# A change to a kernel

A Trainium2 kernel in raw Bass. Each change is traced through the code before it is run; then its result is given, and at the end why.

## The inputs

From the reference program:

~~~python
kernel_name = 'mk_gps_d1_gnn_r32_877eb1'
~~~

The reference program's inputs, by name, type and shape:

~~~text
x: float32 [625, 768]
src: int32 [10625]
dst: int32 [10625]
L0_gnn_W1s: float32 [768, 768]
L0_gnn_b1s: float32 [768]
L0_gnn_W1d: float32 [768, 768]
L0_gnn_b1d: float32 [768]
L0_gnn_attn1: float32 [8, 96]
L0_gnn_ln1_w: float32 [768]
L0_gnn_ln1_b: float32 [768]
L0_gnn_Wos: float32 [768, 768]
L0_gnn_bos: float32 [768]
L0_gnn_Wod: float32 [768, 768]
L0_gnn_bod: float32 [768]
L0_gnn_attno: float32 [1, 768]
L0_gnn_lno_w: float32 [768]
L0_gnn_lno_b: float32 [768]
L0_mix_qkv_w: float32 [2304, 768]
L0_mix_qkv_b: float32 [2304]
L0_mix_proj_w: float32 [768, 768]
L0_mix_proj_b: float32 [768]
L0_mix_proj_mat: float32 [256, 64]
L0_ffn_gate_weight: float32 [8, 768]
L0_ffn_gate_bias: float32 [8]
L0_ffn_w1: float32 [8, 512, 768]
L0_ffn_w2: float32 [8, 768, 512]
L0_ffn_w3: float32 [8, 512, 768]
L0_ffn_sw1: float32 [512, 768]
L0_ffn_sw2: float32 [768, 512]
L0_ffn_sw3: float32 [512, 768]
~~~

## The kernel

This version passes the check below. Parts that the changes do not touch are left out, as marked.

~~~python
from contextlib import ExitStack
import concourse.bass as bass
from concourse import mybir
ACT = mybir.ActivationFunctionType
ALU = mybir.AluOpType
AX = mybir.AxisListType
F32 = mybir.dt.float32
F32R = mybir.dt.float32r
F16 = mybir.dt.float16
I32 = mybir.dt.int32
N = 625
P = 125
T = N // P
D = 768
KC = D // 128
HALF = D // 2
# ... lines 17 to 27 left out
PARTS = ((0, 112), (112, 125))
ROW_PARTS = (((0, 128),),) * 4 + (PARTS,)
HEADS1 = 8
DH1 = D // HEADS1
Z_HEADS = 5
DX = D + HEADS1
# ... lines 34 to 37 left out
ROUTED = EXPERTS - 1
CAP = 128
# ... lines 40 to 42 left out
TREE = N // 2
BL = CAP // 128
JOBS_MIN = -(-2 * N // CAP) // 2 * 2
JOBS = -(-((2 * N + ROUTED * (CAP - 1)) // CAP) // 2) * 2
NB = (JOBS + 2) * BL
# ... lines 48 to 53 left out
def build(nc, x, src, dst, W1s, b1s, W1d, b1d, attn1, ln1_w, ln1_b, Wos, bos, Wod, bod, attno, lno_w,
          lno_b, qkv_wT, qk_bcols, v_brow, proj_wT, proj_b, proj_matT, gate_wT, gate_bias, moe_w, out):
    ctx = ExitStack()
    with ctx:
        def sem(name):
            return ctx.enter_context(nc.semaphore(name))
        def sb(name, shape, dt, stack=ctx):
            return stack.enter_context(nc.sbuf_tensor(name, shape, dt))
        def zone(tensors):
            with ExitStack() as here:
                return [sb(name, shape, dt, here) for name, shape, dt in tensors]
        def dram(name, shape, dt=F32):
            return nc.dram_tensor(name, shape, dt, kind="Internal").ap()
        WL = [DX, D + 1]
        table_src = [dram(f"table_src{l}", (N, WL[l])) for l in range(2)]
        table_dst = [dram(f"table_dst{l}", (N + 1, WL[l])) for l in range(2)]
        HL = [HEADS1, 1]
        dense_logits = [dram(f"dense_logits{l}", (CELLS, HL[l])) for l in range(2)]
        xf_rows = dram("xf_rows", (N, D))
        y_rows = dram("y_rows", (2 * N + 128, D))
        ident = sb("ident", [128, 128], F32)
        iota_i = sb("iota_i", [128, TP], I32)
        iota_h = sb("iota_h", [128, TP], F16)
        edge_i = sb("edge_i", [ET, 2, EP], I32)
# ... lines 78 to 81 left out
        src_i = sb("src_i", [EP, ET], I32)
        dst_i = sb("dst_i", [EP, ET], I32)
        cell_i = sb("cell_i", [EP, ET], I32)
# ... lines 85 to 92 left out
        den = sb("den", [P, T, HEADS1], F32)
        rden = sb("rden", [P, T, HEADS1], F32)
        mix_rden = sb("mix_rden", [P, T, MH], F32)
        qk_bias = sb("qk_bias", [128, 2 * KC], F32)
        cw = sb("cw", [P, T, EXPERTS], F32)
        gate_s = sb("gate_s", [P, T, 8], F32)
        gate_k = sb("gate_k", [P, T, 8], F32)
        gate_r = sb("gate_r", [P, T, 8], F32)
        gate_t = sb("gate_t", [P, T, 8], F32)
        gate_g = sb("gate_g", [P, T, 4], F32)
        gate_b = sb("gate_b", [P, 8], F32)
        gate_w_raw = sb("gate_w_raw", [128, KC, 8], F32)
        gate_w_hi = sb("gate_w_hi", [128, KC, 8], F32R)
        gate_w_lo = sb("gate_w_lo", [128, KC, 8], F32R)
        ones_row = sb("ones_row", [1, P], F32)
        token_i = sb("token_i", [P, T, 2, 2], I32)
        token_f = sb("token_f", [P, T, 2, 2], F32)
        empty_i = sb("empty_i", [128, 1], I32)
        empty_f = sb("empty_f", [128, 1], F32)
        choice = sb("choice", [P, 3, T, 2], F32)
        block_hot = sb("block_hot", [P, 2 * T, NB], F32)
        empty_row = sb("empty_row", [128, NB], F32)
        place = sb("place", [P, T, 8], F32)
        step_f = sb("step_f", [P, T, 8], F32)
        routed = sb("routed", [P, T, 8], F32)
        numbers = sb("numbers", [P, 128], F32)
        job_count = sb("job_count", [P, 8], F32)
        job_end = sb("job_end", [P, 9], F32)
# ... lines 121 to 127 stand in the diff
        lower = sb("lower", [P, P], F32)
        ones = sb("ones", [P, P], F32)
        lst = sb("lst", [128, NB, 4], I32)
        gather_i = sb("gather_i", [128, BL], I32)
        scatter_i = sb("scatter_i", [128, BL], I32)
        counts, rows = zone([("counts", [P, T, N], F32), ("rows", [128, 4, D], F32)])
        (hid,) = zone([("hid", [128, 2, IC, TP], F32R)])
        hid_t, hid_rows, raw4, raw5, y_sb = zone([("hid_t", [128, 2, IC, CAP], F32R), ("hid_rows", [128, INTER], F32),
                                                   ("raw4", [128, PIECE], F32), ("raw5", [128, PIECE], F32), ("y_sb", [128, D], F32)])
        sb("zone_d", [128, T * N + 4 * D], F32)
        raw3, xg = zone([("raw3", [128, PIECE], F32), ("xg", [128, D], F32)])
        _, slot_hot, entries = zone([("under_hot", [128, PIECE], F32), ("slot_hot", [P, 2 * T, 128], F32), ("entries", [P, 2 * T, NB, 3], F32)])
        fs = sb("fs", [P, T, DX], F32)
        (wraw8,) = zone([("wraw8", [128, KC, HALF], F32)])
        xt = sb("xt", [128, T * D], F32)
        xt_v = xt[:, 0:KC * N].rearrange("p (k n) -> p k n", k=KC)
        x2 = xt[0:P, :].rearrange("p (t d) -> p t d", t=T)
        (at,) = zone([("at", [128, 2, KC, TP], F32R)])
        mix_qt, mix_kt, mix_v, mix_kp, mix_kv = zone([
            ("mix_qt", [128, 2, N], F32), ("mix_kt", [128, 2, N], F32), ("mix_v", [P, 2, T, 2, MD + 1], F32),
            ("mix_kp", [P, 2, T, MF], F32), ("mix_kv", [128, 2, 2, MD + 1], F32)])
        de, dl_b, dl_a, dl_c, _, dpt1, tree, elu_o_t, elu_m_t = zone([
            ("de", [P, DE_SLOTS, N], F32), ("dl_b", [128, N * 8], F32), ("dl_a", [128, N * 8], F32), ("dl_c", [128, N * 8], F32),
            ("under_raw", [P, 2 * KC * TP + 4 * KC * HALF + 2 * KC * HALF - DE_SLOTS * N - 3 * N * 8], F32), ("dpt", [P, 4 * N], F32),
            ("tree", [P, TREE * 8], F32), ("elu_o", [P, D], F32), ("elu_m", [P, D], F32)])
        dl1_all = (dl_a, dl_b, dl_c)
        dl1 = tuple(v[0:P, :] for v in dl1_all)
        (atg,) = zone([("atg", [128, 2, KC, CAP], F32R)])
        sb("zone_a", [128, 2 * KC * TP], F32)
        wp0, wp1, wraw0, wraw1, fd_stage = zone([
            ("wp0", [128, 2, KC, HALF], F32R), ("wp1", [128, 2, KC, HALF], F32R),
            ("wraw0", [128, KC, HALF], F32), ("wraw1", [128, KC, HALF], F32), ("fd_stage", [P, T, DX], F32)])
        ring_s, ring_d, hot_s, hot_d = zone([
            ("ring_s", [EP, G, DX], F32), ("ring_d", [EP, G, DX], F32),
            ("hot_s", [EP, G, TP], F16), ("hot_d", [EP, G, TP], F16)])
        _, mix_w, pmt, v_row, mix_out, mix_qp = zone([
            ("under_ring", [P, 2 * G * DX], F32), ("mix_w", [128, 2, KC, 3 * 128], F32),
            ("pmt", [128, MF], F32), ("v_row", [1, D], F32), ("mix_out", [P, T, MH, MD + 1], F32),
            ("mix_qp", [128, 2, 2, N], F32)])
        _, wraw9, wp8, wp9 = zone([
            ("under_ring2", [P, 2 * G * DX], F32), ("wraw9", [128, KC, HALF], F32),
            ("wp8", [128, 2, KC, HALF], F32R), ("wp9", [128, 2, KC, HALF], F32R)])
        wp, wraw = [wp0, wp1] * 4 + [wp8, wp9], [wraw0, wraw1] * 4 + [wraw8, wraw9]
        _, neg = zone([
            ("under_neg", [P, 6 * KC * HALF + T * DX], F32), ("neg", [128, NEG_W], F32)])
        dl2_all, dpt2, elu_o2, elu_m2 = zone([
            ("dl2", [128, T, N], F32), ("dpt2", [P, 4 * N], F32), ("elu_o2", [P, D], F32), ("elu_m2", [P, D], F32)])
        _, gnn, _, xf = zone([
            ("under_gnn", [P, 2 * G * DX], F32), ("gnn", [P, T, D], F32),
            ("under_xf", [P, 6 * 6 * INTER - 2 * G * DX - 2 * T * D], F32), ("xf", [P, T, D], F32)])
# ... lines 178 to 189 stand in the diff
        edge_f_ready, edge_tr_full, idx_ready = sem("edge_f_ready"), sem("edge_tr_full"), sem("idx_ready")
        mix_ones = sem("mix_ones")
        small_loaded = sem("small_loaded")
        rows_loaded = {name: sem("rows_" + name) for name in ("gat1", "ln1", "attn2", "gat2s", "gat2d", "ln2", "proj")}
        ln_var, ln_std, ln_done = sem("ln_var"), sem("ln_std"), sem("ln_done")
        tr_full, tr_hi, tr_lo = sem("tr_full"), sem("tr_hi"), sem("tr_lo")
        raw_loaded = [sem(f"raw_loaded{i}") for i in range(2)]
        w_hi, w_lo = sem("w_hi"), sem("w_lo")
        mm_full, mm_used = sem("mm_full"), sem("mm_used")
        src_written = [sem(f"src_written{l}") for l in range(2)]
        dst_written = [sem(f"dst_written{l}") for l in range(2)]
        pool_turn = sem("pool_turn")
        pool_const = sem("pool_const")
        neg_ready, filled = sem("neg_ready"), [sem(f"filled{l}") for l in range(2)]
        gathered = [sem(f"gathered{j}") for j in range(G)]
        ext_ready, att_scaled = sem("ext_ready"), sem("att_scaled")
        z_ready, mul_ready = [sem(f"z_ready{l}") for l in range(2)], [sem(f"mul_ready{l}") for l in range(2)]
        z_moved = sem("z_moved")
        edge_done = [sem(f"edge_done{l}") for l in range(2)]
        scattered = [sem(f"scattered{w}") for w in range(W)]
        hot_square, hot_d_ready = sem("hot_square"), sem("hot_d_ready")
        hot_ready, hot_used, counts_ready = sem("hot_ready"), sem("hot_used"), sem("counts_ready")
        dl_loaded = [[sem(f"dl_loaded{l}_{i}") for i in range((3, T)[l])] for l in range(2)]
        max_ready = [sem(f"max_ready{l}") for l in range(2)]
        exp_ready = [sem(f"exp_ready{l}") for l in range(2)]
        probs_ready = [sem(f"probs_ready{l}") for l in range(2)]
        pt_full = [sem(f"pt_full{l}") for l in range(2)]
        pt_copied = [sem(f"pt_copied{l}") for l in range(2)]
        agg_full = [sem(f"agg_full{l}") for l in range(2)]
        elu_min = [sem(f"elu_min{l}") for l in range(2)]
        elu_max = [sem(f"elu_max{l}") for l in range(2)]
        elu_exp = [sem(f"elu_exp{l}") for l in range(2)]
        out_ready = [sem(f"out_ready{l}") for l in range(2)]
        mixc_loaded = sem("mixc_loaded")
        mixw_loaded = [sem(f"mixw_loaded{i}") for i in range(2)]
        mix_full, mix_used = sem("mix_full"), sem("mix_used")
        mixr_done = sem("mixr_done")
        mixo_done = sem("mixo_done")
        xagain_loaded = sem("xagain_loaded")
        gate_full, gate_exp, gate_done = sem("gate_full"), sem("gate_exp"), sem("gate_done")
        gw_hi, gw_lo = sem("gw_hi"), sem("gw_lo")
        eraw_loaded = [sem(f"eraw_loaded{i}") for i in range(6)]
        dispatch_const, xf_stored = sem("dispatch_const"), sem("xf_stored")
        routed_ready, place_full, place_read = sem("routed_ready"), sem("place_full"), sem("place_read")
        jobs_ready, entries_ready, list_full, list_ready = (sem(n) for n in ("jobs_ready", "entries_ready", "list_full", "list_ready"))
        landed = sem("landed")
# ... lines 236 to 242 stand in the diff
            ("up_full", "silu_done", "hid_f", "hid_hi", "hid_lo"))
        down_full, down_used = sem("down_full"), sem("down_used")
        out_stored = sem("out_stored")
        step = sem("step")
        astep = sem("astep")
        def pt_psum(u):
            return ps[0:P, 2 * (u % 2):2 * (u % 2) + 2, :].rearrange("p a b -> p (a b)")[:, 512 - 4 * P:512 + P]
        z_ps = ps[:, 7, 0:Z_HEADS * DH1]
        att_ps = ps[:, 6:8, :].rearrange("p a b -> p (a b)")[:, 1024 - D:1024]
        def tr_psum(n, t):
            if n == 0:
                b = 2 * ((t + 2) % 4)
            elif n == 1:
                b = 6
            else:
                b = 2 * (t % 2) if n == 3 else 4
            return (ps[:, b:b + 2, :].rearrange("p a b -> p (a b)")[:, 512 - 4 * P:512 + 2 * P]
                    .rearrange("p (k n) -> p k n", k=KC))
        def first(g):
            return isinstance(g, int) and g == 0
        def jobs(eng, start, body, finish):
            start()
            for g in range(2):
                body(g)
            with eng.Fori(1, JOBS_MIN // 2) as m:
                for parity in range(2):
                    body(2 * m + parity)
            eng.wait_ge(jobs_ready, 1)
            count = eng.value_load(jobs_i[0:1, 0:1], min_val=JOBS_MIN, max_val=JOBS)
            with eng.Fori(JOBS_MIN // 2, JOBS // 2) as m:
# ... lines 273 to 275 left out
            finish(eng.value_load(jobs_i[0:1, 1:2], min_val=JOBS_MIN - 1, max_val=JOBS - 1))
        def tg_psum():
            return (ps[:, 2:4, :].rearrange("p a b -> p (a b)")[:, 1024 - D:1024]
# ... lines 279 to 286 left out
        cell_rows = [[dense_logits[l][t * P * N:(t * P + 128) * N, :].rearrange("(p s) h -> p (s h)", p=128) for t in range(T)]
# ... lines 288 to 299 left out
        def row(v):
            return v.rearrange("(a d) -> a d", a=1).to_broadcast([128, D])
        @block.sync
        def _(sp):
            for t in range(T):
                for a, b in ROW_PARTS[t]:
                    sp.dma_start(b1_all[a:b, t, :], x[t * P + a:t * P + b, :]).then_inc(x_loaded[t], 16)
# ... lines 307 to 320 left out
            sp.dma_start(gate_b[:, :], gate_bias.rearrange("(a d) -> a d", a=1).to_broadcast([P, 8])).then_inc(small_loaded, 16)
# ... lines 322 to 329 left out
            def store_table(l, n):
                table, rows_of, written = ((table_src[l], fs, src_written[l]), (table_dst[l], fd_stage, dst_written[l]))[n]
                for t in range(T):
# ... lines 333 to 336 left out
                    if n == 1 and t == 0:
                        sp.dma_start(table[N:N + 1, :], rows_of[0:1, 0, 0:WL[l]]).then_inc(written, 16)
            def load_logits(l):
# ... lines 340 to 344 left out
                for c in range(T):
                    if l == 1:
                        sp.dma_start(dl2_all[:, c, :], cell_rows[l][c]).then_inc(dl_loaded[l][c], 16)
# ... lines 348 to 407 left out
                    store_xf()
                if q >= 4:
                    sp.wait_ge(up_lo, q - 3)
                load_piece(ROUTED, q, q % 4)
            def load_pieces(g, qs):
                at_job = slice(g, g + 1) if isinstance(g, int) else bass.ds(g, 1)
                e = sp.value_load(job_expert[0:1, at_job], min_val=0, max_val=ROUTED)
                for q in qs:
                    if q >= 4:
                        if not first(g):
                            sp.wait_ge(w2_lo, 2 * g + q - 3)
                    elif not first(g):
                        sp.wait_ge(up_lo, 4 * g + q + 1)
                    elif q < 2:
                        sp.wait_ge(w2_lo, q + 1)
                    else:
                        sp.wait_ge(up_lo, q + 1)
                    load_piece(e, q, q)
            def load_job(g):
                load_pieces(g + 1, range(4))
                load_pieces(g, (4, 5))
            sp.wait_ge(jobs_ready, 1)
            load_pieces(0, range(4))
            sp.wait_ge(down_full, 10)
            load_job(0)
            with sp.Fori(1, JOBS_MIN) as g:
                load_job(g)
            count = sp.value_load(jobs_i[0:1, 0:1], min_val=JOBS_MIN, max_val=JOBS)
# ... lines 436 to 448 stand in the diff
        @block.gpsimd
        def _(pool):
            pool.memset(ident[:, :], 0.0).then_inc(const_ready, 1)
            pool.wait_ge(const_ready, 1)
            pool.affine_select(out=ident[:, :], in_=ident[:, :], compare_op=ALU.not_equal, fill=1.0, base=0,
                               pattern=[[-1, 128]], channel_multiplier=1).then_inc(const_ready, 1)
            pool.iota(iota_i[:, :], pattern=[[1, TP]], base=0, channel_multiplier=0).then_inc(const_ready, 1)
            pool.memset(eps_ln[:, :], LN_EPS).then_inc(const_ready, 1)
            pool.iota(edge_i[:, 0, :], pattern=[[1, EP]], base=0, channel_multiplier=0)
            pool.iota(edge_i[:, 1, :], pattern=[[0, EP]], base=N, channel_multiplier=0).then_inc(pads_ready, 1)
            pool.memset(neg[:, :], NEG).then_inc(neg_ready, 1)
            pool.memset(ones[:, :], 1.0)
            pool.memset(lower[:, :], 1.0).then_inc(pool_const, 1)
            pool.wait_ge(pool_const, 1)
            pool.iota(empty_i[:, :], pattern=[[0, 1]], base=2 * N + 1, channel_multiplier=1)
            pool.iota(token_i[:, :, :, 0], pattern=[[P, T], [0, 2]], base=0, channel_multiplier=1)
            pool.iota(token_i[:, :, :, 1], pattern=[[2 * P, T], [1, 2]], base=1, channel_multiplier=2).then_inc(dispatch_const, 1)
            pool.affine_select(out=lower[:, :], in_=lower[:, :], compare_op=ALU.is_gt, fill=0.0, base=0,
                               pattern=[[1, P]], channel_multiplier=-1).then_inc(dispatch_const, 1)
            def edges(l):
                def edge_rows(t):
                    return slice(0, EP if t < ET - 1 else LAST_ROWS)
                def gather_src(t):
                    j, p = t % G, edge_rows(t)
                    pool.indirect_dma_start(
                        out=ring_s[p, j, 0:WL[l]], out_offset=None, in_=table_src[l],
                        in_offset=bass.IndirectOffsetOnAxis(ap=src_i[p, t:t + 1], axis=0)).then_inc(gathered[j], 16)
                def gather_dst(t):
# ... lines 477 to 513 left out
            def scatter_rows(g):
                if not first(g):
                    pool.wait_ge(landed, 16 * g)
# ... lines 517 to 520 left out
                pool.indirect_dma_start(
                    out=y_rows, out_offset=bass.IndirectOffsetOnAxis(ap=scatter_i[:, 0:1], axis=0),
                    in_=y_sb[:, :], in_offset=None).then_inc(landed, 16)
# ... lines 524 to 539 left out
        def _(act):
            ticks = [0]
            def after(ins):
                ticks[0] += 1
                ins.then_inc(astep, 1)
                act.wait_ge(astep, ticks[0])
# ... lines 546 to 569 left out
            act.dma_start(cell_fill[0], neg[:, :].unsqueeze(1).to_broadcast([128, fills[0], NEG_W])).then_inc(filled[0], 16)
            weights_hi([1])
            weights_hi([2, 3])
            act.dma_start(cell_fill[1], neg[:, :].unsqueeze(1).to_broadcast([128, fills[1], NEG_W])).then_inc(filled[1], 16)
# ... lines 574 to 595 left out
            for c in range(T):
                act.copy(counts[:, c, 0:512], ps[0:P, c, :])
                b, o = (5, c * 113) if c < 4 else (6, 0)
                last = act.copy(counts[:, c, 512:N], ps[0:P, b, o:o + 113])
            last.then_inc(counts_ready, 1)
            def dense(l):
                H = HL[l]
                pt = dpt1 if l == 0 else dpt2
                def exps(u):
# ... lines 605 to 611 left out
                    else:
                        o = i = dl2[:, c, :]
                    act.activation(o, i, ACT.Exp, bias=mxv[:, c, h:h + 1]).then_inc(exp_ready[l], 1)
                def copy_probs(v):
# ... lines 616 to 619 left out
                    act.copy(pt[:, m * N:(m + 1) * N], pt_psum(v)).then_inc(pt_copied[l], 1)
# ... lines 621 to 755 left out
        def _(dve):
            ticks = [0]
            def after(ins):
                ticks[0] += 1
                ins.then_inc(step, 1)
                dve.wait_ge(step, ticks[0])
# ... lines 762 to 769 left out
            def normalise(t, src, dst):
                return dve.tensor_scalar(dst, src, mv[:, t, 0:1], rstd[:, t:t + 1], ALU.subtract, ALU.mult)
            def normalise_rows(t, v):
                after(dve.scalar_tensor_tensor(out=v, in0=v, scalar=mv[:, t, 0:1], in1=rows[0:P, 0, :],
                                               op0=ALU.subtract, op1=ALU.mult))
                return dve.scalar_tensor_tensor(out=v, in0=v, scalar=rstd[:, t:t + 1], in1=rows[0:P, 1, :],
                                                op0=ALU.mult, op1=ALU.add)
# ... lines 777 to 785 left out
            def products_out(q, dest, bias_row, name, attention=False, tiles=range(T)):
                h = q % 2
                dve.wait_ge(rows_loaded[name], 48 if name == "gat1" else 16)
                for t in tiles:
                    u = 5 * q + t
                    dve.wait_ge(mm_full, u + 1)
                    dve.tensor_tensor(dest[:, t, h * HALF:(h + 1) * HALF], ps[0:P, u % 4, 0:HALF],
                                      rows[0:P, bias_row, h * HALF:(h + 1) * HALF], ALU.add).then_inc(mm_used, 1)
                    if attention:
                        dve.wait_ge(mm_used, u + 1)
                        heads = HL[q // 4]
                        DH = D // heads
                        for a in range(heads * h // 2, heads * (h + 1) // 2):
                            part = slice(a * DH, (a + 1) * DH)
                            last = dve.tensor_tensor_reduce(elu_o_t[:, part], dest[:, t, part], rows[0:P, 2, part], 0.2, 0.0,
                                                            ALU.mult, ALU.add, dest[:, t, D + a:D + a + 1])
                        if h == 1:
                            last.then_inc(ext_ready, 1)
            for t in range(T + 3):
                if t < T:
                    dve.wait_ge(x_loaded[t], 16 * len(ROW_PARTS[t]))
# ... lines 807 to 831 left out
            dve.tensor_scalar(dst_bias[:, :], dst_f[:, :], -0.25, None, ALU.mult)
            dve.scalar_tensor_tensor(out=cell_i[:, :], in0=dst_f[:, :], scalar=float(N), in1=src_f[:, :],
                                     op0=ALU.mult, op1=ALU.add).then_inc(idx_ready, 1)
            dve.wait_ge(dispatch_const, 2)
            dve.tensor_copy(numbers[:, :], iota_i[0:P, 0:128])
# ... lines 837 to 843 left out
            def scale_attention(l):
                dve.wait_ge(ext_ready, (2 * l + 2) * T)
                dve.tensor_scalar((rows[:, 2, :], att_ps)[l], rows[:, 2, :], 0.8, None, ALU.mult).then_inc(att_scaled, 1)
            def landed_rows(l, t):
                dve.wait_ge(gathered[t % G], gathers(l, t))
            def edge_sum(l, t):
                j = t % G
                dve.tensor_tensor(ring_s[:, j, 0:WL[l]], ring_s[:, j, 0:WL[l]], ring_d[:, j, 0:WL[l]], ALU.add).then_inc(z_ready[l], 1)
            def edges_first():
                def hot(t):
                    if t >= G:
                        dve.wait_ge(hot_used, t - G + 1)
                    dve.tensor_scalar(hot_s[:, t % G, :], iota_h[:, :], src_f[:, t:t + 1], None, ALU.is_equal).then_inc(hot_ready, 1)
# ... lines 857 to 859 left out
                def summed(t):
                    landed_rows(0, t)
                    v = ring_s[:, t % G, Z:DX]
                    dve.tensor_tensor(v, v, ring_d[:, t % G, Z:DX], ALU.add)
                    dve.wait_ge(z_moved, t + 1)
                    dve.tensor_tensor(z_ps, z_ps, ring_s[:, t % G, 0:Z], ALU.add).then_inc(z_ready[0], 1)
                def weigh(t):
                    dve.wait_ge(z_ready[0], t + 1)
                    o = by_head(ring_d[:, t % G, :])
                    dve.scalar_tensor_tensor(out=o[:, 0:Z_HEADS, 0:DH1], in0=z_ps.rearrange("p (h d) -> p h d", d=DH1), scalar=0.0,
                                             in1=rows[:, 2, 0:Z].rearrange("p (h d) -> p h d", d=DH1), op0=ALU.max, op1=ALU.mult)
                    dve.scalar_tensor_tensor(out=o[:, Z_HEADS:HEADS1, 0:DH1],
                                             in0=ring_s[:, t % G, Z:D].rearrange("p (h d) -> p h d", d=DH1), scalar=0.0,
                                             in1=rows[:, 2, Z:D].rearrange("p (h d) -> p h d", d=DH1), op0=ALU.max, op1=ALU.mult)
                    dve.tensor_copy(o[:, :, DH1:DH1 + 1], ring_s[:, t % G, D:DX].unsqueeze(2)).then_inc(mul_ready[0], 1)
                def heads(t):
                    dve.wait_ge(mul_ready[0], t + 1)
                    dve.tensor_reduce(logits[:, t, :], by_head(ring_d[:, t % G, :]), AX.X, ALU.add).then_inc(edge_done[0], 1)
# ... lines 878 to 888 left out
            def edges_second():
                def weigh(t):
                    dve.wait_ge(z_ready[1], t + 1)
                    j = t % G
                    dve.scalar_tensor_tensor(out=ring_d[:, j, 0:D], in0=ring_s[:, j, 0:D], scalar=0.0, in1=att_ps,
                                             op0=ALU.max, op1=ALU.mult, accum_out=head_sum[:, t % 2, 0:1]).then_inc(mul_ready[1], 1)
                def total(t):
                    dve.wait_ge(mul_ready[1], t + 1)
                    dve.tensor_tensor(logits[:, t, 0:1], head_sum[:, t % 2, 0:1], ring_s[:, t % G, D:D + 1], ALU.add).then_inc(edge_done[1], 1)
# ... lines 898 to 912 left out
            def divide(t):
                dve.tensor_tensor(b1[:, t, :].rearrange("p (h d) -> p h d", d=MD), mix_out[:, t, :, 0:MD],
                                  mix_rden[:, t, :].unsqueeze(2).to_broadcast([P, MH, MD]), ALU.mult).then_inc(mixo_done, 1)
            def project(i):
# ... lines 917 to 927 left out
                elif i < PROJ_STEPS:
# ... lines 929 to 932 left out
                    dve.tensor_tensor(x2[:, t, q * HALF:(q + 1) * HALF], ps[0:P, u % 4, 0:HALF],
                                      b1[:, t, q * HALF:(q + 1) * HALF], ALU.add).then_inc(mm_used, 1)
            edges_first()
            def dense(l):
                H = HL[l]
                DH = D // H
                elu_o, elu_m = elu_o_t[:, :], elu_m_t[:, :]
                def maxima(c):
                    dve.wait_ge(dl_loaded[l][c], 16)
                    after(dve.tensor_reduce(mxv[:, c, 0:1], dl2[:, c:c + 1, :], AX.X, ALU.max))
# ... lines 943 to 951 left out
                def joined(c):
                    w = TREE * 8 // 8
                    after(dve.tensor_copy(tree[:, w:w + 8], dl1[c % 3][:, 2 * TREE * 8:N * 8]))
                    after(dve.tensor_reduce(mxv[:, c, :], tree[:, 0:w + 8].rearrange("p (s h) -> p h s", h=H), AX.X, ALU.max))
                    negate(c)
                def negate(c):
                    dve.tensor_scalar(mxv[:, c, 0:H], mxv[:, c, 0:H], -1.0, None, ALU.mult).then_inc(max_ready[l], 1)
                def probs(u):
                    c, h = divmod(u, H)
                    dve.wait_ge(exp_ready[l], u + 1)
                    e = de[:, u % DE_SLOTS, :] if l == 0 else dl2[:, c, :]
                    dve.tensor_tensor_reduce(e, e, counts[:, c, :], 1.0, 0.0, ALU.mult, ALU.add,
# ... lines 964 to 976 left out
                for u in range(H * T + OUT_LAG + 2):
# ... lines 978 to 989 left out
                    if rest == 0 and 1 <= c <= T:
# ... lines 991 to 996 left out
                        for b in range(2):
                            last = dve.tensor_tensor(
                                elu_o[:, b * HALF:(b + 1) * HALF].rearrange("p (h d) -> p h d", d=DH),
                                pv[:, b, :].rearrange("p (h d) -> p h d", d=DH),
                                rden[:, c, 4 * b:4 * b + 4].unsqueeze(2).to_broadcast([P, 4, DH]), ALU.mult)
                        after(last)
                        dve.tensor_scalar(elu_m, elu_o, 0.0, None, ALU.min).then_inc(elu_min[l], 1)
                        dve.scalar_tensor_tensor(out=elu_o, in0=elu_o, scalar=0.0, in1=b1[:, c, :],
                                                 op0=ALU.max, op1=ALU.add).then_inc(elu_max[l], 1)
# ... lines 1006 to 1008 left out
                    if rest == 0 and 1 <= c <= T:
# ... lines 1010 to 1012 left out
                        dve.scalar_tensor_tensor(out=b1[:, c, :], in0=elu_m, scalar=-1.0, in1=elu_o,
                                                 op0=ALU.add, op1=ALU.add).then_inc(out_ready[l], 1)
# ... lines 1015 to 1025 left out
            def second():
                dve.wait_ge(mm_used, 50)
                dve.memset(at[:, :, :, N:TP].bitcast(F32), 0.0)
# ... lines 1029 to 1031 left out
                for c in range(T + 1):
                    if c < T:
                        dve.wait_ge(agg_full[1], c + 1)
                        pv = ps[0:P, 4 + 2 * (c % 2):6 + 2 * (c % 2), 0:HALF]
                        dve.tensor_scalar(elu_m2[:, :].rearrange("p (a d) -> p a d", a=2), pv, rden[:, c, 0:1], 0.0,
                                          ALU.mult, ALU.min).then_inc(elu_min[1], 1)
                    if c >= 1:
                        o = gnn[:, c - 1, :]
                        ln_rstd(2, c - 1)
                        after(dve.scalar_tensor_tensor(out=o, in0=o, scalar=mv[:, c - 1, 0:1], in1=rows[0:P, 0, :],
                                                       op0=ALU.subtract, op1=ALU.mult))
                        after(dve.scalar_tensor_tensor(out=x2[:, c - 1, :], in0=o, scalar=rstd[:, c - 1:c], in1=x2[:, c - 1, :],
                                                       op0=ALU.mult, op1=ALU.add))
                        ln_stats(c - 1, x2[:, c - 1, :])
                    if c >= 3:
                        transposed_lo(3, c - 3)
                    if c < T:
                        dve.wait_ge(elu_exp[1], c + 1)
                        dve.wait_ge(elu_max[1], c + 1)
                        dve.scalar_tensor_tensor(out=gnn[:, c, :], in0=elu_m2[:, :], scalar=-1.0, in1=elu_o2[:, :],
                                                 op0=ALU.add, op1=ALU.add).then_inc(out_ready[1], 1)
                        dve.wait_ge(out_ready[1], c + 1)
                        ln_stats(c, gnn[:, c, :])
                    if c >= 1:
                        ln_rstd(3, c - 1)
                        normalise(c - 1, x2[:, c - 1, :], xf[:, c - 1, :]).then_inc(ln_done, 1)
# ... lines 1058 to 1089 left out
            split_lo(None, (2, 3))
            def cmp(o, a, b, op):
                after(dve.tensor_tensor(o, a, b, op))
            dve.wait_ge(gate_exp, 1)
            after(dve.tensor_scalar(gate_s[:, :, :], gate_s[:, :, :], 1.0, None, ALU.add))
            after(dve.reciprocal(gate_s[:, :, :], gate_s[:, :, :]))
            after(dve.tensor_tensor(gate_k[:, :, :], gate_s[:, :, :], gate_b[:, :].unsqueeze(1).to_broadcast([P, T, 8]), ALU.add))
            pairs = gate_k[:, :, :].rearrange("p t (g e) -> p t g e", e=2)
            after(dve.tensor_tensor(gate_g[:, :, :], pairs[:, :, :, 0], pairs[:, :, :, 1], ALU.add))
            def ranks(score, n):
                after(dve.memset(gate_r[:, :, 0:n], 0.0))
                for i in range(n):
                    o = score[:, :, i:i + 1]
                    if i > 0:
                        dve.tensor_tensor(gate_t[:, :, 0:i], o.to_broadcast([P, T, i]), score[:, :, 0:i], ALU.is_gt)
                    if i + 1 < n:
                        dve.tensor_tensor(gate_t[:, :, i + 1:n], o.to_broadcast([P, T, n - i - 1]), score[:, :, i + 1:n], ALU.is_ge)
                    after(dve.memset(gate_t[:, :, i:i + 1], 0.0))
                    after(dve.tensor_tensor(gate_r[:, :, 0:n], gate_r[:, :, 0:n], gate_t[:, :, 0:n], ALU.add))
            ranks(gate_g, 4)
            after(dve.tensor_scalar(gate_t[:, :, 0:4], gate_r[:, :, 0:4], 2.0, -BIG, ALU.is_ge, ALU.mult))
            gt2 = gate_t[:, :, 0:4].unsqueeze(3).to_broadcast([P, T, 4, 2])
            after(dve.tensor_tensor(pairs, pairs, gt2, ALU.add))
            ranks(gate_k, 8)
            after(dve.tensor_scalar(gate_t[:, :, :], gate_r[:, :, :], 2.0, None, ALU.is_lt))
            after(dve.tensor_tensor(gate_s[:, :, :], gate_s[:, :, :], gate_t[:, :, :], ALU.mult))
            after(dve.tensor_reduce(gate_g[:, :, 0:1].rearrange("p t a -> p (t a)"), gate_s[:, :, :], AX.X, ALU.add))
            after(dve.tensor_scalar(gate_g[:, :, 0:1], gate_g[:, :, 0:1], 1e-6, None, ALU.add))
# ... lines 1118 to 1125 stand in the diff
                entry(j, cw[:, :, 0:8], choice[:, 2, :, j])
            after(dve.memset(before[:, 0, :], 0.0))
            def places():
                dve.wait_ge(place_full, 1)
                dve.tensor_copy(place[:, :, :], ps[0:P, 3, 320:360].rearrange("p (t e) -> p t e", t=T))
                dve.tensor_copy(step_f[:, :, :], ps[0:P, 3, 360:400].rearrange("p (t e) -> p t e", t=T)).then_inc(place_read, 1)
                dve.wait_ge(place_read, 1)
                for t in range(T):
                    after(dve.tensor_tensor(before[:, t + 1, :], before[:, t, :], step_f[:, t, :], ALU.add))
                after(dve.tensor_scalar(job_count[:, :], before[:, T, :], 0.0, None, ALU.is_gt))
                for m in range(CAP, N, CAP):
                    after(dve.scalar_tensor_tensor(out=job_count[:, :], in0=before[:, T, :], scalar=float(m),
                                                   in1=job_count[:, :], op0=ALU.is_gt, op1=ALU.add))
                after(dve.memset(job_end[:, 0:1], 0.0))
                for e in range(ROUTED):
                    after(dve.tensor_tensor(job_end[:, e + 1:e + 2], job_end[:, e:e + 1], job_count[:, e:e + 1], ALU.add))
                after(dve.tensor_tensor(job_cmp[:, :, :], numbers[:, 0:JOBS + 1].unsqueeze(2).to_broadcast([P, JOBS + 1, 8]),
                                        job_end[:, 1:9].unsqueeze(1).to_broadcast([P, JOBS + 1, 8]), ALU.is_ge))
# ... lines 1144 to 1149 stand in the diff
                after(dve.tensor_scalar(blocks_f[:, :, :], place[:, :, :], 128.0, None, ALU.is_ge))
                for m in range(256, N, 128):
                    after(dve.scalar_tensor_tensor(out=blocks_f[:, :, :], in0=place[:, :, :], scalar=float(m),
                                                   in1=blocks_f[:, :, :], op0=ALU.is_ge, op1=ALU.add))
                dve.scalar_tensor_tensor(out=place[:, :, :], in0=blocks_f[:, :, :], scalar=-128.0, in1=place[:, :, :],
                                         op0=ALU.mult, op1=ALU.add)
                after(dve.tensor_tensor(list_block[:, :, :], list_block[:, :, :], blocks_f[:, :, :], ALU.add))
                for j in range(2):
                    entry(j, place[:, :, :], choice[:, 0, :, j])
                    entry(j, list_block[:, :, :], choice[:, 1, :, j])
                def of_choice(c, width):
                    return choice[:, c, :, :].rearrange("p t j -> p (t j)").unsqueeze(2).to_broadcast([P, 2 * T, width])
                dve.tensor_tensor(slot_hot[:, :, :], numbers[:, :].unsqueeze(1).to_broadcast([P, 2 * T, 128]), of_choice(0, 128), ALU.is_equal)
                after(dve.tensor_tensor(block_hot[:, :, :], numbers[:, 0:NB].unsqueeze(1).to_broadcast([P, 2 * T, NB]), of_choice(1, NB), ALU.is_equal))
                for c in range(3):
                    v = (of_choice(2, NB) if c == 2 else
                         token_f[:, :, :, c].rearrange("p t j -> p (t j)").unsqueeze(2).to_broadcast([P, 2 * T, NB]))
                    last = dve.tensor_tensor(entries[:, :, :, c], block_hot[:, :, :], v, ALU.mult)
                last.then_inc(entries_ready, 1)
            def read_list():
                dve.wait_ge(list_full, 1)
                v = ps[:, 3, 400:400 + 3 * NB].rearrange("p (b c) -> p b c", c=3)
                dve.tensor_copy(lst[:, :, 0], v[:, :, 0])
                dve.tensor_copy(lst[:, :, 2].bitcast(F32), v[:, :, 2])
                after(dve.tensor_scalar(empty_row[:, :], v[:, :, 1], 0.0, empty_f[:, 0:1], ALU.is_equal, ALU.mult))
                dve.scalar_tensor_tensor(out=lst[:, :, 1], in0=v[:, :, 1], scalar=-1.0, in1=empty_row[:, :],
                                         op0=ALU.add, op1=ALU.add).then_inc(list_ready, 1)
            dve.wait_ge(xf_stored, 16 * len(PARTS) * T)
            split_lo(None, (4, 5))
            for j in range(IC):
                a = 4 * (j % 2) + 2
                dve.wait_ge(silu_done, j + 1)
                dve.tensor_tensor(silu[:, j % 2, 0:314], silu[:, j % 2, 0:314], ps[:, a, 0:314], ALU.mult)
                dve.tensor_tensor(silu[:, j % 2, 314:TP], silu[:, j % 2, 314:TP], ps[:, a + 1, 0:312], ALU.mult).then_inc(hid_f, 1)
# ... lines 1184 to 1190 left out
            for u in range(10):
# ... lines 1192 to 1195 left out
                dve.tensor_tensor(x2[:, t, h * HALF:(h + 1) * HALF], x2[:, t, h * HALF:(h + 1) * HALF],
                                  ps[0:P, down_bank(u), 0:HALF], ALU.add).then_inc(down_used, 1)
            def tokens_lo(g):
                dve.wait_ge(tg_hi, g + 1)
                dve.tensor_tensor(atg[:, 1, :, :], tg_psum(), atg[:, 0, :, :].bitcast(F32), ALU.subtract).then_inc(tg_lo, 1)
            def hidden_lo(g):
                dve.wait_ge(hid_hi, g + IC + 1)
                dve.tensor_tensor(hid_t[:, 1, :, :], ps[:, HT_BANK, :].rearrange("p (j n) -> p j n", j=IC),
                                  hid_t[:, 0, :, :].bitcast(F32), ALU.subtract).then_inc(hid_lo, 1)
            def weighted(g):
                if not first(g):
                    dve.wait_ge(landed, 16 * g)
                w = lst[:, bass.ds(g, 1), 2].bitcast(F32)
                for h in range(2):
                    dve.wait_ge(down_full, 2 * g + h + 11)
                    dve.tensor_scalar(y_sb[:, h * HALF:(h + 1) * HALF], ps[:, DOWN_BANKS[h], 0:HALF], w, None, ALU.mult).then_inc(down_used, 1)
            def start():
                tokens_lo(0)
            def body(g):
                if not first(g):
                    hidden_lo(g - 1)
                split_lo(g + 1, (0, 1))
                dve.wait_ge(silu_done, g + IC + 1)
                if not first(g):
                    dve.wait_ge(ht_full, g)
                dve.tensor_tensor(hid_rows[:, :], silu[:, 0, 0:INTER], ps[:, 1, :], ALU.mult).then_inc(hid_f, 1)
                tokens_lo(g + 1)
                split_lo(g + 1, (2, 3))
                if not first(g):
                    weighted(g - 1)
                split_lo(g, (4, 5))
            def finish(last):
# ... lines 1228 to 1239 stand in the diff
                pe.matmul(o, lt(0), r(0), start=start, stop=False)
                pe.matmul(o, lt(0), r(1), start=False, stop=False)
                return pe.matmul(o, lt(1), r(0), start=False, stop=stop)
            def transposes(n, t, src):
                if n == 2:
                    pe.wait_ge(mixo_done, t + 1)
                else:
                    pe.wait_ge(ln_done, (n - (n == 3)) * T + t + 1)
                back = (4, 1, 1, 2)[n]
                if t >= back:
                    pe.wait_ge(tr_lo, n * T + t - back + 1)
                elif n == 1:
                    pe.wait_ge(elu_min[0], 4)
                elif n == 3:
                    pe.wait_ge(pt_copied[1], T)
                for k in range(KC):
                    last = pe.transpose(tr_psum(n, t)[:, k, :], src[:, t, k * 128:(k + 1) * 128], ident[0:P, 0:P])
                last.then_inc(tr_full, 1)
            def products(q, n, tiles=range(T)):
                pe.wait_ge(w_lo, q + 1)
                for t in tiles:
                    pe.wait_ge(tr_lo, n * T + t + 1)
                    u = 5 * q + t
                    if u >= 4:
                        pe.wait_ge(mm_used, u - 3)
                    if q >= 8:
                        for r in (3, 1):
                            pe.matmul(ps[0:P, u % 4, 0:HALF], ones_row[:, :], rows[0:1, r, (q - 8) * HALF:(q - 7) * HALF],
# ... lines 1268 to 1287 left out
            cbanks = [(c, 0, 0, 512) for c in range(T)] + [(5 if c < 4 else 6, c * 113 if c < 4 else 0, 512, N) for c in range(T)]
# ... lines 1289 to 1298 left out
            def dense(l):
                H = HL[l]
                DH = D // H
                pt = dpt1 if l == 0 else dpt2
                for u in range(H * T + AGG_LAG):
                    if u < H * T:
# ... lines 1305 to 1308 left out
                        e = de[:, u % DE_SLOTS, :] if l == 0 else dl2[:, c, :]
# ... lines 1310 to 1315 left out
                    if v >= 0:
# ... lines 1317 to 1321 left out
                        for part in range(1 if H > 1 else 2):
# ... lines 1323 to 1325 left out
                            for s in range(T):
                                last = pe.matmul(o, pt[:, m * N + s * P:m * N + (s + 1) * P], fs[:, s, col:col + w],
# ... lines 1328 to 1414 left out
            w2v = [we[:, 4 + s, :].rearrange("p (k d) -> p k d", d=D) for s in range(2)]
            pe.wait_ge(up_lo, 4)
            for j in range(IC):
# ... lines 1418 to 1430 left out
                if j == 1:
                    pe.wait_ge(hid_f, 1)
                    pe.wait_ge(dispatch_const, 2)
                    pe.wait_ge(routed_ready, 1)
                    rt = routed[:, :, :].rearrange("p t e -> p (t e)")
# ... lines 1436 to 1513 left out
MIX_COLS = ((0, 313), (313, N))
# ... lines 1515 to 1525 left out
def lay_out(inputs):
# ... lines 1527 to 1533 left out
    g['qk_bcols'] = a['L0_mix_qkv_b'][:2 * D].reshape(2 * KC, 128).T
    g['v_brow'] = a['L0_mix_qkv_b'][2 * D:].reshape(1, D)
# ... lines 1536 to 1548 left out
def kernel(**inputs):
# ... lines 1550 to 1560 left out
    args['out'] = nc.dram_tensor("out_0_dram", (N, D), _mybir.dt.from_np(_np.dtype('float32')), kind="ExternalOutput").ap()
# ... lines 1562 to 1564 left out
~~~

## The check

Each version is built for the chip and then run in the instruction-level simulator with its race detector on. The run must end, and the outputs must be finite and agree with the reference within bounds. A version can fail by a data race, a semaphore race, a deadlock, NaN or inf, wrong values, a read of memory that it has not written, or a refusal by the build. The simulator fills memory that was never written with NaN and refuses most reads of bytes that still belong to an earlier tile.

## Change 1, to the kernel above

~~~diff
--- before.py
+++ after.py
@@ -121,7 +121,7 @@
         job_cmp = sb("job_cmp", [P, JOBS + 1, 8], F32)
         job_expert_f = sb("job_expert_f", [P, JOBS + 1], F32)
         job_expert = sb("job_expert", [P, JOBS + 1], I32)
-        jobs_i = sb("jobs_i", [P, 2], I32)
+        jobs_i = sb("jobs_i", [P, 3], I32)
         blocks_f = sb("blocks_f", [P, T, 8], F32)
         list_block = sb("list_block", [P, T, 8], F32)
         before = sb("before", [P, T + 1, 8], F32)
@@ -178,12 +178,13 @@
         (we,) = zone([("we", [128, 6, 6 * INTER], F32R)])
         _, eraw, silu = zone([("under_we", [128, 6 * 6 * INTER], F32), ("eraw", [128, 3, PIECE], F32),
                               ("silu", [128, 2, TP], F32)])
-        (y_in_all,) = zone([("y_in", [128, T, 2, D], F32)])
-        dl2, y_in = dl2_all[0:P], y_in_all[0:P]
+        (y_late_all,) = zone([("y_late", [128, T, D], F32)])
+        dl2 = dl2_all[0:P]
         raws = [eraw[:, 0, :], eraw[:, 1, :], eraw[:, 2, :], raw3[:, :], raw4[:, :], raw5[:, :]]
         sb("zone_c", [128, 6 * 6 * INTER + 3 * PIECE + 2 * TP - T * D], F32)
         b1_all = sb("b1", [128, T, D], F32)
         b1 = b1_all[0:P]
+        y_all = (b1_all, y_late_all)
         ps = ctx.enter_context(nc.psum_tensor("ps", [128, 8, 512], F32))
         x_loaded = [sem(f"x_loaded{t}") for t in range(T)]
         idx_loaded, const_ready, pads_ready = sem("idx_loaded"), sem("const_ready"), sem("pads_ready")
@@ -236,7 +237,7 @@
         gather_i_ready, scatter_i_ready = sem("gather_i_ready"), sem("scatter_i_ready")
         xg_loaded, ht_full = sem("xg_loaded"), sem("ht_full")
         tg_full, tg_hi, tg_lo, w1_used = sem("tg_full"), sem("tg_hi"), sem("tg_lo"), sem("w1_used")
-        y_loaded = [sem(f"y_loaded{t}") for t in range(T)]
+        y_loaded = [[sem(f"y_loaded{j}{t}") for t in range(T)] for j in range(2)]
         sum_done = sem("sum_done")
         up_hi, up_lo, w2_hi, w2_lo = (sem(n) for n in ("up_hi", "up_lo", "w2_hi", "w2_lo"))
         up_full, silu_done, hid_f, hid_hi, hid_lo = (sem(n) for n in
@@ -436,13 +437,18 @@
             with sp.Fori(JOBS_MIN, JOBS) as g:
                 with sp.If(count > g):
                     load_job(g)
+            def load_y(j):
+                for t in range(T):
+                    for a, b in ROW_PARTS[t]:
+                        sp.dma_start(y_all[j][a:b, t, :], y_rows[2 * (P * t + a):2 * (P * t + b), :]
+                                     .rearrange("(p j) d -> p j d", j=2)[:, j, :]).then_inc(y_loaded[j][t], 16)
+            lower_done = sp.value_load(jobs_i[0:1, 2:3], min_val=-(-N // CAP), max_val=JOBS)
+            sp.wait_ge(landed, 16 * lower_done)
+            load_y(0)
             sp.wait_ge(landed, 16 * count)
+            load_y(1)
             for t in range(T):
-                for a, b in ROW_PARTS[t]:
-                    sp.dma_start(y_in_all[a:b, t, :, :], y_rows[2 * (P * t + a):2 * (P * t + b), :]
-                                 .rearrange("(p j) d -> p j d", j=2)).then_inc(y_loaded[t], 16)
-            for t in range(T):
-                sp.wait_ge(sum_done, 2 * t + 2)
+                sp.wait_ge(sum_done, T + t + 1)
                 for a, b in PARTS:
                     sp.dma_start(out[t * P + a:t * P + b, :], x2[a:b, t, :]).then_inc(out_stored, 16)
             sp.wait_ge(out_stored, 16 * len(PARTS) * T)
@@ -1118,8 +1124,15 @@
             after(dve.reciprocal(gate_g[:, :, 0:1], gate_g[:, :, 0:1]))
             after(dve.tensor_tensor(cw[:, :, 0:8], gate_s[:, :, :], gate_g[:, :, 0:1].to_broadcast([P, T, 8]), ALU.mult))
             dve.tensor_scalar(routed[:, :, :], gate_r[:, :, :], 2.0, None, ALU.is_lt).then_inc(routed_ready, 1)
+            dve.wait_ge(routed_ready, 1)
+            after(dve.scalar_tensor_tensor(out=gate_t[:, :, :], in0=numbers[:, 0:8].unsqueeze(1).to_broadcast([P, T, 8]), scalar=1.0,
+                                           in1=routed[:, :, :], op0=ALU.add, op1=ALU.mult))
+            after(dve.tensor_reduce(gate_g[:, :, 0:1].rearrange("p t a -> p (t a)"), gate_t[:, :, :], AX.X, ALU.max))
+            after(dve.tensor_tensor(gate_t[:, :, :], gate_t[:, :, :], gate_g[:, :, 0:1].to_broadcast([P, T, 8]), ALU.is_equal))
+            after(dve.scalar_tensor_tensor(out=gate_r[:, :, :], in0=routed[:, :, :], scalar=-3.0, in1=gate_t[:, :, :],
+                                           op0=ALU.mult, op1=ALU.add))
             def entry(j, values, o):
-                after(dve.tensor_scalar(step_f[:, :, :], gate_r[:, :, :], float(j), None, ALU.is_equal))
+                after(dve.tensor_scalar(step_f[:, :, :], gate_r[:, :, :], float(j - 3), None, ALU.is_equal))
                 after(dve.tensor_tensor(step_f[:, :, :], step_f[:, :, :], values, ALU.mult))
                 after(dve.tensor_reduce(o, step_f[:, :, :], AX.X, ALU.add))
             for j in range(2):
@@ -1144,6 +1157,7 @@
                 after(dve.tensor_reduce(job_expert_f[:, :], job_cmp[:, :, :], AX.X, ALU.add))
                 dve.tensor_copy(job_expert[:, :], job_expert_f[:, :])
                 dve.tensor_scalar(jobs_i[:, 1:2], job_end[:, 8:9], -1.0, None, ALU.add)
+                dve.tensor_copy(jobs_i[:, 2:3], job_end[:, 7:8])
                 dve.tensor_copy(jobs_i[:, 0:1], job_end[:, 8:9]).then_inc(jobs_ready, 1)
                 after(dve.tensor_tensor(place[:, :, :], place[:, :, :], before[:, 0:T, :], ALU.add))
                 after(dve.tensor_scalar(list_block[:, :, :], job_end[:, 0:8].unsqueeze(1).to_broadcast([P, T, 8]), float(BL), None, ALU.mult))
@@ -1228,12 +1242,12 @@
                 hidden_lo(last)
                 weighted(last)
             jobs(dve, start, body, finish)
-            for t in range(T):
-                dve.wait_ge(y_loaded[t], 16 * len(ROW_PARTS[t]))
-                for j in range(2):
-                    dve.tensor_tensor(x2[:, t, :], x2[:, t, :], y_in[:, t, j, :], ALU.add).then_inc(sum_done, 1)
-                    if j == 0:
-                        dve.wait_ge(sum_done, 2 * t + 1)
+            for j in range(2):
+                for t in range(T):
+                    dve.wait_ge(y_loaded[j][t], 16 * len(ROW_PARTS[t]))
+                    if j == 1:
+                        dve.wait_ge(sum_done, t + 1)
+                    dve.tensor_tensor(x2[:, t, :], x2[:, t, :], y_all[j][0:P, t, :], ALU.add).then_inc(sum_done, 1)
         @block.tensor
         def _(pe):
             def mm3(o, lt, r, start, stop):
~~~

### Trace

1. The diff, hunk by hunk.
   - `jobs_i` grows from [P, 2] to [P, 3], 4 bytes more per partition.
   - `y_in` [128, T, 2, D] gives way to `y_late` [128, T, D] in the same `zone` place. `y_all = (b1_all, y_late_all)` is new. The `zone_c` size line is unchanged.
   - `y_loaded` becomes 2 x T semaphores, five more.
   - SP: `load_y(j)` reads one row of each pair in `y_rows`. `load_y(0)` follows `landed >= 16 * lower_done`, and `load_y(1)` follows `16 * count`. The store waits for `sum_done >= T + t + 1`.
   - DVE gate: four added instructions rewrite `gate_r` to a code, and `entry` compares with `j - 3`.
   - DVE places: `jobs_i[:, 2:3]` is copied from `job_end[:, 7:8]`.
   - DVE tail: the sums run j outer, t inner.

2. Sizes. T = 5 and D = 768. `y_in` took 5*2*768*4 = 30720 bytes and `y_late` takes 15360. Zones take no room of their own: `zone` leaves its stack at once, and the backing tensor follows. `y_late` starts where `y_in` started, at the base of zone_c, and covers its first half, so it fits. The backing of zone_c and b1 is unchanged. Growth is 4 bytes before any padding. Operands `b1_all` and `y_late_all` are F32 [128, T, D], so `y_all[j][0:P, t, :]` is [125, 768], which matches `x2[:, t, :]`.

3. Gate code. `gate_r` holds ranks 0..7 after `ranks(gate_k, 8)`. `routed` is 1 where rank < 2, so two experts per token. `numbers` is [P, 128] and holds 0..127, copied from `iota_i` earlier on DVE. `(numbers + 1) * routed` gives e+1 for the selected ones and 0 elsewhere. The max is the higher expert plus 1. `is_equal` gives 1 at the higher expert only, because unselected entries are 0 and the max is at least 2. Then `routed * -3 + gate_t` gives -3 for the lower, -2 for the higher and 0 elsewhere. `entry(0)` tests -3 and `entry(1)` tests -2. For experts 3 and 6: `gate_t` has 4 and 7, max 7, codes -3 and -2. Choice 0 is the lower expert and choice 1 the higher.

4. Is each same-engine read after write guarded there? `routed` is followed by `dve.wait_ge(routed_ready, 1)`, and the four added instructions each sit in `after`. `gate_g[:, :, 0:1]` was read by the `cw` product inside `after`, so overwriting it is ordered. `gate_t` was last read under `after`. `gate_r` is read by `routed`, which is complete. PE also waits `routed_ready` at 1 and of these tensors reads only `routed`. The dependency on `gate_r` by later printed lines is `entry` alone; `places` uses `place`, `step_f` and `before`. The broadcasts have shape [P, T, 8]. `numbers` was written much earlier, with many waited instructions between. This holds.

5. Does the token list still point to the right rows? `token_i[..., 1]` is 2*(P*t + p) + j + 1, so column j of a token lands in row 2*token + j after the -1. Row parity is j. Weight `cw` goes through `entry(j, cw, choice[:, 2, :, j])`, place and block through the same j. The three agree.

6. When has every j = 0 row landed? Jobs are numbered by expert: `job_end[e]` is the running count, and `job_end[:, 7:8]` is the sum over experts 0..6. A lower expert of two distinct experts is at most 6, since `ROUTED` experts number 8 (`job_end` is [P, 9]). All j = 0 entries therefore lie in jobs below `job_end[7]`. Each job's `scatter_rows` increments `landed` by 16 and waits `landed >= 16 * g` before the next scatter. Thus `landed >= 16 * lower_done` means that jobs 0..lower_done-1 are complete: 16 each, one in flight at a time. The Trainium skill's DMA page warns that two DMAs in flight sharing a semaphore can fill a count early; the wait in `scatter_rows` closes that here.

7. Minimum of `lower_done`: `min_val=-(-N // CAP)` = ceil(625/128) = 5. The 625 lower choices over experts 0..6 need at least ceil(625/128) = 5 jobs. Maximum JOBS: 2N + 8*127 = 2266, over 128 is ceil 18, so JOBS = 18. The bound is legal. JOBS_MIN is ceil(1250/128) = 10, // 2 * 2 = 10. `lower_done` cannot exceed `count`.

8. Is `jobs_i[:, 2:3]` visible to SP? The copy sits before `tensor_copy(jobs_i[:, 0:1]...).then_inc(jobs_ready, 1)` on DVE. Only the last carries the increment. The preceding `job_expert` copy and `jobs_i[:, 1:2]` use the same idiom: an in-order DVE queue, where completion of the last covers earlier ones. `job_end` was last written under `after`. SP waited `jobs_ready` before. `value_load` of column 2 is within [P, 3].

9. Does a later scatter race with `load_y(0)`? SP is placed after the load loop for every job, so it has passed `load_job(count-1)`, whose waits concern jobs near the end. Scatters of the last jobs can still be running into `y_rows` while `load_y(0)` reads. Jobs from `lower_done` on belong to expert 7, which is the higher choice of each of its tokens, so they write odd rows 2*token + 1. Their empty slots: an unfilled slot has v[..., 1] = 0, giving `empty_f - 1`, with `empty_i` = 2N+1+p, so row 2N + p, past 1250. `load_y(0)` reads even rows below 1250 only. Bytes are disjoint.

10. Would a race detector see them as disjoint? An indirect scatter has a data-dependent destination, and `out=y_rows` names the whole tensor. If the detector took the declared tensor range, the overlap would be reported as a race. In the kernel itself consecutive scatters into `y_rows` are ordered by `landed`, so they offer no evidence. The Trainium skill does not say how the detector treats it. On the actual addresses no byte is shared; this remains the open risk.

11. Is `b1` free as destination of `load_y(0)`? Its readers: `project` adds `b1` into `x2`, and dense uses b1 earlier. `transposes` at n = 2 probably read mix rows in b1. All end before `x2` final, `xf`, and the gate. `jobs_ready` comes from `places`, after `xf` on DVE; PE's readers fed `mm_used`, on which `second` waits at 50. Nothing printed in the MoE part names b1, and b1 stands outside the zones. The 128-row shape matches `b1_all[a:b, t, :]`; parts (0,128) for t < 4 write partitions 125..127, which are allocated.

12. Is `y_late` free at `load_y(1)`? It lies at the base of zone_c, where `we` lies. Range 15360 bytes; `we` slots are 6*512*4 = 12288 bytes each if INTER is 512, so slots 0 and 1 are overwritten. The old `y_in` overlaid slots 0, 1 and 2 after the same `landed >= 16 * count`. But prefetches for job `count` write `we` via split_lo(g+1): DVE writes (0,1) and (2,3) of the next job before `weighted` of the last, and ACT hi parts precede lo. `weighted(last)` comes after these in DVE order, and its result feeds the last scatter, so `landed` covers both slots. PE reads of slots for the last job precede down_full. SP raw loads go to `eraw`, beyond the base. Closed.

13. Descriptor shape: rows for j step 2*D in DRAM, with contiguous 768 runs; source (128, 768) matches the destination. t = 4 uses parts 0..112 and 112..125: rows 2*(500+125) = 1250 at most. For t < 4, b = 128 reaches token 503, row 1006, with neighbours' rows also written by jobs. All even rows have landed by then, since each token has a lower choice.

14. Tail. `sum_done` after j = 0: 5. For j = 1, t: wait t+1, add, giving 6+t. The store waits T+t+1: t = 0 needs 6, t = 4 needs 10. DVE increments in order, so 6 means the first j = 1 sum. j = 0 targets `x2[:, t]`, last updated under `down_used` well before. y_loaded waits 16 for t < 4 and 32 at t = 4, two DMAs giving exactly 32. No deadlock: SP's `load_y(0)` does not wait on DVE's tail, and scatters are issued on Pool.

15. Weighing: the arithmetic, counts and lifetimes hold. The riskiest access is `load_y(0)` reading even rows beside expert 7's scatters; the expert-ordered `job_end[:, 7:8]` and the -3/-2 coding separate the bytes. A conservative detector would turn this into a data race. The forecast is a pass, with that reservation.

Verdict before the run: it passes the check (chance of passing: 75 in 100).

### Result

The version passed the check. It also gave the right result on a Trainium2 chip.

## Why change 1 passed

A near version failed with a semaphore race:

~~~text
SemaphoreRace: SP (I-560) increments semaphore 231:y_loaded0 from 16 to 32 and is not ordered after DVE (I-7455)'s wait for it >= 16, which can be met by SP (I-551) (incremented it to 16) and also by this update: on hardware the wait may pass after either.
~~~

From that version to this one:

~~~diff
--- before.py
+++ after.py
@@ -238,5 +238,5 @@
         xg_loaded, ht_full = sem("xg_loaded"), sem("ht_full")
         tg_full, tg_hi, tg_lo, w1_used = sem("tg_full"), sem("tg_hi"), sem("tg_lo"), sem("w1_used")
-        y_loaded = [sem(f"y_loaded{t}") for t in range(T)]
+        y_loaded = [[sem(f"y_loaded{j}{t}") for t in range(T)] for j in range(2)]
         sum_done = sem("sum_done")
         up_hi, up_lo, w2_hi, w2_lo = (sem(n) for n in ("up_hi", "up_lo", "w2_hi", "w2_lo"))
@@ -442,5 +442,5 @@
                     for a, b in ROW_PARTS[t]:
                         sp.dma_start(y_all[j][a:b, t, :], y_rows[2 * (P * t + a):2 * (P * t + b), :]
-                                     .rearrange("(p j) d -> p j d", j=2)[:, j, :]).then_inc(y_loaded[t], 16)
+                                     .rearrange("(p j) d -> p j d", j=2)[:, j, :]).then_inc(y_loaded[j][t], 16)
             lower_done = sp.value_load(jobs_i[0:1, 2:3], min_val=-(-N // CAP), max_val=JOBS)
             sp.wait_ge(landed, 16 * lower_done)
@@ -1245,5 +1245,5 @@
             for j in range(2):
                 for t in range(T):
-                    dve.wait_ge(y_loaded[t], 16 * len(ROW_PARTS[t]) * (j + 1))
+                    dve.wait_ge(y_loaded[j][t], 16 * len(ROW_PARTS[t]))
                     if j == 1:
                         dve.wait_ge(sum_done, t + 1)
~~~

The easiest break is in completion counting. `load_y(0)` and `load_y(1)` are issued by one SP queue, and nothing there makes SP wait for DVE's first wait, or for the first set's own increments, before issuing the second set. In the near version both passes raise `y_loaded[t]`. For `t = 0` the first raises it to 16 and the second to 32, while DVE waits for 16. The message says that wait can be met by either update.

The line `y_loaded = [[sem(f"y_loaded{j}{t}") for t in range(T)] for j in range(2)]`, with `.then_inc(y_loaded[j][t], 16)` and `dve.wait_ge(y_loaded[j][t], 16 * len(ROW_PARTS[t]))`, gives each wait only its own increments: 16, or 32 for the two parts at `t = 4`. The DMA page states the same rule: one semaphore per in-flight slot.

The early read of `y_rows` holds because code -3 marks the lower expert and `job_end[:, 7:8]` ends the jobs of experts 0 to 6. Expert 7 writes odd rows or padding.

The destination `b1` is less free than it looks. The `zone_c` size ends in `- T * D`, so, if allocation is sequential, `b1` overlies `silu` and part of `eraw`. With at most one expert 7 job, DVE's order in `body` places the last `silu` read and the last splits out of `eraw` before `weighted(g - 1)`, whose scatter `lower_done` counts. With two or more such jobs this order gives no clearance, and nothing printed shows how many the run had.

The trace in hindsight. The forecast was right. Steps 3, 5 and 6 decided it, and step 14 counted the waits without asking why two semaphore sets are needed.

Step 11, "b1 stands outside the zones", is false: the `zone_c` size subtracts 3840 floats, so `b1` likely covers `silu` (2 * 626 = 1252 floats) and about 2588 floats of `eraw`. The real clearance was not found.

Step 12, "SP raw loads go to `eraw`": pieces 3 to 5 go to `raw3`, `raw4`, `raw5`.

Step 7, "over 128 is ceil 18": the code floors to 17, then rounds up to even 18.

Step 13, "reaches token 503": the last is 502.

The result settles step 10's detector doubt for this run. Step 11 guessed at `transposes`; step 12 assumed INTER.

To carry over. When one batch of DMA loads is split into two passes on one queue, check that each consumer wait for less than the total of both passes has a semaphore that only its own pass raises, or that the later pass's increments are ordered after that wait or after the increments it counts. When a buffer is reused earlier than before, add up the zone sizes to see which live tensors share its bytes.
